# A change to a kernel

A Trainium2 kernel in raw Bass. Each change is traced through the code before it is run; then its result is given, and at the end why.

## The inputs

The reference program's inputs, by name, type and shape:

~~~text
L0_attn_x: float32 [2, 2048, 256]
L0_attn_rms_w: float32 [256]
L0_attn_Wf_w: float32 [256, 256]
L0_attn_Wf_b: float32 [256]
L0_attn_Wzg_w: float32 [256, 256]
L0_attn_Wz_w: float32 [256, 256]
L0_attn_Wga_w: float32 [256, 256]
L0_attn_Wgb_w: float32 [256, 256]
L0_attn_Wout_w: float32 [256, 256]
L0_attn_Wout_b: float32 [256]
L0_ffn_Wr: float32 [256, 4]
L0_ffn_br: float32 [4]
L0_ffn_Wg: float32 [4, 256, 1024]
L0_ffn_Wu: float32 [4, 256, 1024]
L0_ffn_Wd: float32 [4, 1024, 256]
L1_attn_W_in: float32 [1024, 256]
L1_attn_conv_w: float32 [512, 4]
L1_attn_conv_b: float32 [512]
L1_attn_W_x: float32 [160, 512]
L1_attn_W_dt: float32 [512, 128]
L1_attn_b_dt: float32 [512]
L1_attn_A_log: float32 [512, 16]
L1_attn_D: float32 [512]
L1_attn_W_out: float32 [256, 512]
L1_attn_b_out: float32 [256]
L1_ffn_weight: float32 [256, 256]
L1_ffn_bias: float32 [256]
~~~

## The kernel

This version passes the check below. Parts that the changes do not touch are left out, as marked.

~~~python
from contextlib import ExitStack
import concourse.bass as bass
from concourse import mybir
P = 128
B, T, D = 2, 2048, 256
KB = D // P
TILES = B * T // P
TPC = 4
CH = TPC * P
CPB = T // CH
CHUNKS = B * CPB
TPB = T // P
S0 = 256
SB = S0 // P
NE, FF = 4, 1024
FB = FF // P
# ... lines 17 to 22 stand in the diff
EPS = 1e-5
# ... lines 24 to 29 left out
U32 = mybir.dt.uint32
# ... lines 31 to 39 left out
def build(nc, a, out):
    with ExitStack() as ctx:
        def sem(name):
# ... lines 43 to 52 stand in the diff
        w_x = sb(ctx, "w_x", [P, DB, DR + SPLIT + DS])
# ... lines 54 to 61 left out
        dest_u = sb(ctx, "dest_u", [P, TILES], U32)
        top_w = sb(ctx, "top_w", [P, TILES])
        idx4 = sb(ctx, "idx4", [P, TPC], U32)
        neg_half = sb(ctx, "neg_half", [P, TILES])
        l0 = ExitStack()
        x_sb = sb(l0, "x_sb", [P, TILES, D])
# ... lines 68 to 73 left out
        bias_f = sb(l0, "bias_f", [PARTS, 3 * D + PARTS])
# ... lines 75 to 81 stand in the diff
        tmp0 = sb(l0, "tmp0", [P, 4, TILES])
        rstd0 = sb(l0, "rstd0", [P, TILES])
        rr0 = sb(l0, "rr0", [P, TILES])
        rt = sb(l0, "rt", [P, 8, TILES, NE])
# ... lines 86 to 92 stand in the diff
        z_sb = sb(l0, "z_sb", [P, SB, CH], BF16)
        og_sb = sb(l0, "og_sb", [P, SB, CH], BF16)
        h_sb = sb(l0, "h_sb", [P, SB, CH], BF16)
        gated = sb(l0, "gated", [P, SB, CH], BF16)
        carry0 = sb(l0, "carry0", [P, SB], BF16)
# ... lines 98 to 111 stand in the diff
        l0.close()
        l1 = ExitStack()
# ... lines 114 to 122 left out
        x1 = [sb(l1, f"x1_{b}", [P, TPC, D]) for b in range(B)]
        carry1 = [sb(l1, f"carry1_{b}", [P, DS, DB]) for b in range(B)]
        dbu = [sb(l1, f"dbu{i}", [P, DB, CH]) for i in range(2)]
        hst = [sb(l1, f"hst{i}", [P, DB, CH]) for i in range(STATE_BUFS)]
# ... lines 127 to 141 stand in the diff
        ld_small = sem("ld_small")
# ... lines 143 to 146 left out
        zero_set = sem("zero_set")
        pool_passed = sem("pool_passed")
        sp_passed = sem("sp_passed")
        zero_filled = sem("zero_filled")
# ... lines 151 to 174 left out
        mix_added = sem("mix_added")
# ... lines 176 to 182 stand in the diff
        silu_ready = sem("silu_ready")
        hid_ready = sem("hid_ready")
        hid_turned = sem("hid_turned")
# ... lines 186 to 207 stand in the diff
        soft_ready = sem("soft_ready")
# ... lines 209 to 227 left out
        out_ready = sem("out_ready")
# ... lines 229 to 234 left out
        def wait_past(eng, semaphore, value):
            if not isinstance(value, int) or value > 0:
                eng.wait_ge(semaphore, value)
        @block.sync
        def _(sp):
            half = TILES // 2
            for i in range(2):
                for q in range(4):
                    lo = i * half + q * half // 4
                    sp.dma_start(x_sb[:, lo:lo + half // 4, :], a["x"][:, lo:lo + half // 4, :]).then_inc(ld_x[i], 16)
            for t, name in ((cols0, "cols0"), (w_r, "w_r"), (tri, "tri"), (small, "small"), (bias_f, "bias_f"),
                            (ident, "ident")):
# ... lines 247 to 291 stand in the diff
                sp.dma_start(out[:, bass.ds(b * TPB + j * TPC, TPC), :], o_st[:]).then_inc(stored, 16)
            def store_c(q):
                sp.wait_ge(m_free, group(q - 1, G_BC) + 1)
                sp.sem_inc(sp_passed, 1)
                sp.dma_start(c_rows[bass.ds(q, 1), :, :], bc_rows[DS:2 * DS, :]).then_inc(c_stored, 16)
            def load_c(q, m):
                if m == 0:
                    sp.wait_ge(c_stored, 16 * q + 16)
                    sp.sem_inc(sp_passed, 1)
# ... lines 301 to 308 left out
            def scan(q, b, j, ahead, before):
                for m in range(DS // 2):
                    load_c(q, m)
                    if m == 0 and ahead is not None:
                        load_chunk(q + 1, 1 - b, ahead)
                    if m == 5 and before:
# ... lines 315 to 321 stand in the diff
            with sp.Fori(1, CPB - 1) as j:
# ... lines 323 to 326 left out
            store_chunk(CHUNKS - 1, 1, CPB - 1)
# ... lines 328 to 334 stand in the diff
            pool.wait_ge(set_done, 3)
            first, second = slice(0, TILES // 2), slice(TILES // 2, TILES)
            for k, (dst, src, part) in enumerate(((rstd0, 0, first), (rstd0, 0, second), (rr0, 1, slice(0, TILES)))):
                pool.wait_ge(stats_ready, k + 1)
                pool.tensor_tensor(dst[:, part], tmp0[:, src, part], neg_half[:, part],
                                   ALU.pow).then_inc(rstd_ready, 1)
            pool.wait_ge(zero_filled, 16 * (ROWS // TPC))
            with pool.Fori(0, CHUNKS) as c:
                pool.wait_ge(st_ready, c + 1)
                pool.sem_inc(pool_passed, 1)
                for i in range(TPC):
                    pool.indirect_dma_start(
# ... lines 347 to 365 stand in the diff
# ... lines 366 to 370 left out
            def result(q, b, h):
                two = slice(2 * h, 2 * h + 2)
# ... lines 373 to 385 stand in the diff
                        gate_y(q - 1)
                    pool.wait_ge(carry_done, g + 1)
                    pool.wait_ge(c_loaded[n // 2 % 2], 64 * q + 16 * (n // 4 + 1))
                    h = hst[n % STATE_BUFS]
                    c = c_bc[:, n % STATE_BUFS, :].unsqueeze(1).broadcast_to([P, DB, CH])
                    pool.tensor_tensor(h[:], h[:], c, ALU.mult).then_inc(hc_ready, 1)
                    if n in (6, 7) and before:
# ... lines 393 to 410 stand in the diff
            def turn_normed(c, u):
                wait_past(act, logits_ready, c - 1)
                for k in range(KB):
                    act.wait_ge(xn_turned, KB * c + k + 1)
                    act.copy(normedT[u][:, k, :], bank[2 * u + k][:]).then_inc(xnT_ready, 1)
# ... lines 416 to 427 left out
            def mixer(c, ahead):
                for s in range(SB):
# ... lines 430 to 435 left out
                    act.activation(sg_z[:, s, :], bank[2 + PROJ_ZG][:], ACT.Sigmoid).then_inc(sig_ready, 1)
                    act.wait_ge(proj_ready, r + PROJ_GA + 1)
                    act.activation(sg_a[:, s, :], bank[2 + PROJ_GA][:], ACT.Sigmoid).then_inc(sig_ready, 1)
                if ahead:
                    turn_inputs(c + 1)
            act.wait_ge(zero_filled, 16 * (ROWS // TPC))
            turn_inputs(0)
            mixer(0, True)
            with act.Fori(1, CHUNKS - 1) as c:
                mixer(c, True)
            mixer(CHUNKS - 1, False)
            def turn_in(j):
                act.wait_ge(xg_turned, j + 1)
                act.copy(xgT, bank[0][:, 0:D]).then_inc(xgT_ready, 1)
            def gate(j, half):
                act.wait_ge(up_ready, 2 * j + half + 1)
                act.activation(silu_g[:, half, :], bank[1 + 2 * half][:], ACT.Silu).then_inc(silu_ready, 1)
            def turn_hidden(j, half):
                act.wait_ge(hid_turned, 2 * j + half + 1)
                act.copy(hidT[:, half * FB // 2:(half + 1) * FB // 2, :], bank[5 + half][:]).then_inc(hidT_ready, 1)
            act.wait_ge(ld_w1, 16 * 7)
# ... lines 457 to 462 stand in the diff
            act.wait_ge(bw_turned, 1)
# ... lines 464 to 477 stand in the diff
            act.wait_ge(layer0_done, 5)
# ... lines 479 to 490 stand in the diff
                    act.activation(g_silu[:], g_silu[:], ACT.Silu).then_inc(gates_ready, 1)
# ... lines 492 to 494 left out
            def x_half(t, d):
                M = take(t, G_X + d)
                act.wait_ge(v_pre, PRE_STEPS * (t + 1) + PRE_HALO)
                act.copy(xpad[:, d, KC - 1:], M[:]).then_inc(m_free, 1)
# ... lines 499 to 563 left out
            def scan(q, b, j, before):
                ahead = j is not None
                for n in range(DS):
                    g = DS * q + n
                    for d in range(DB):
                        u = DB * g + d
                        if n == 0 and d == 0:
                            act.wait_ge(delta_ready, q + 1)
                        act.wait_ge(scan_done, u + 1)
                        act.activation(dA[:, d, :], delta[b][:, d, :], ACT.Exp,
                                       scale=negA[:, d, n:n + 1]).then_inc(dA_ready, 1)
                        if d == 1:
# ... lines 576 to 583 stand in the diff
            scan(1, 1, 1, True)
            with act.Fori(1, CPB - 1) as j:
                for b in range(B):
# ... lines 587 to 593 stand in the diff
        def _(v):
            steps = [0]
            def then(ins):
                steps[0] += 1
                ins.then_inc(v0, 1)
                v.wait_ge(v0, steps[0])
            def statistics(i):
# ... lines 601 to 617 left out
                v.tensor_scalar(tmp0[:, 0, part], var, EPS, None, ALU.add).then_inc(stats_ready, 1)
            def normed_tiles(c, u):
# ... lines 620 to 626 stand in the diff
# ... lines 627 to 668 left out
            def per_expert(x):
# ... lines 670 to 676 stand in the diff
                                 per_expert(br), ALU.add))
            then(v.tensor_reduce(rs[:, 0, :], logits, AX_X, ALU.max))
            v.tensor_tensor(shift, logits, per_tile(rs[:, 0, :]), ALU.subtract).then_inc(shifted, 1)
# ... lines 680 to 703 left out
            then(v.scalar_tensor_tensor(cum, per_expert(start), float(P), cum, ALU.mult, ALU.add))
# ... lines 705 to 710 stand in the diff
                                 start[0:1, 1:NE].unsqueeze(1).broadcast_to([1, n_slot, NE - 1]), ALU.is_ge))
            then(v.tensor_reduce(eidf[:, :, NE - 1], ef, AX_X, ALU.add))
            v.tensor_copy(eid[:], eidf[:, :, NE - 1]).then_inc(eid_ready, 1)
            def mixer(c, b, ahead):
# ... lines 715 to 720 left out
# ... lines 721 to 728 stand in the diff
# ... lines 729 to 748 left out
                for h in range(2):
                    v.wait_ge(mix_ready, 2 * c + h + 1)
                    if h == 0:
# ... lines 752 to 758 stand in the diff
# ... lines 759 to 772 left out
            v.tensor_tensor(bw_t[:], bw_t[:], bw_w, ALU.add).then_inc(bw_ready, 1)
            v.wait_ge(ld_w1, 16 * 7)
            v.tensor_copy(pick[:], pick_f[:]).then_inc(pick_ready, 1)
            def hidden(j, half):
# ... lines 777 to 802 stand in the diff
# ... lines 803 to 807 left out
# ... lines 808 to 843 stand in the diff
                        d = 2 * pair + i
# ... lines 845 to 851 stand in the diff
            def low_part(q, b):
                v.wait_ge(b_high, q + 1)
                low = b_split[b][SPLIT:SPLIT + DS, :]
                v.tensor_tensor(low, shared(G_BC)[SPLIT:SPLIT + DS, :], low.bitcast(F32),
                                ALU.subtract).then_inc(m_free, 1)
# ... lines 857 to 873 stand in the diff
                        v.tensor_copy(halo[1 - b][:], xpad[:, :, CH:CH + KC - 1])
# ... lines 875 to 892 left out
            def result(q, b):
                for h in range(2):
                    two = slice(2 * h, 2 * h + 2)
# ... lines 896 to 904 stand in the diff
                                    bank[4 + n % 2][:].unsqueeze(1).broadcast_to([P, DB, CH]), ALU.mult
# ... lines 906 to 908 left out
                for n in range(DS):
# ... lines 910 to 916 left out
                    for d in range(DB):
                        u = DB * g + d
                        v.wait_ge(dA_ready, u + 1)
                        v.tensor_tensor_scan(h[:, d, :], dA[:, d, :], dbu[n % 2][:, d, :],
                                             carry1[b][:, n, d:d + 1], ALU.mult, ALU.add).then_inc(scan_done, 1)
# ... lines 922 to 943 stand in the diff
        @block.tensor
        def _(pe):
# ... lines 946 to 1022 left out
            mixer(CHUNKS - 1, False)
# ... lines 1024 to 1033 stand in the diff
                    pe.wait_ge(xgT_ready, j + 1)
                for n, w in enumerate((w_g, w_u)):
                    for k in range(KB):
                        ins = pe.matmul(bank[1 + 2 * half + n][:], xgT[:, k, :],
                                        w[:, bass.ds(e * (KB * FF) + (k * FF + half * HALF), HALF)],
                                        start=(k == 0), stop=(k == KB - 1))
                ins.then_inc(up_ready, 1)
            def turn_hidden(j, half):
                pe.wait_ge(hid_ready, 2 * j + half + 1)
                for i in range(FB // 2):
                    ins = pe.transpose(bank[5 + half][:, i * P:(i + 1) * P], hid[:, half, i * P:(i + 1) * P],
                                       ident[:])
# ... lines 1046 to 1052 stand in the diff
                    ins = pe.matmul(bank[7][:, 0:D], hidT[:, i, :], w_d[:, bass.ds(e * (FB * D) + i * D, D)],
                                    start=(i == 0), stop=(i == FB - 1))
# ... lines 1055 to 1087 stand in the diff
                wait_past(pe, m_free, group(turn, g) - 1)
                return shared(g)
            def skip(turn, g, n):
                wait_past(pe, m_free, group(turn, g))
# ... lines 1092 to 1098 stand in the diff
                ins.then_inc(m_full, 1)
# ... lines 1100 to 1163 left out
            def spread(q, b, n):
                g = DS * q + n
                if n == 0:
                    pe.wait_ge(m_free, group(q - 1, G_BC) + 1)
                wait_past(pe, dbu_ready, g - 1)
                pe.matmul(bank[4 + n % 2][:], pick[:, n:n + 1].broadcast_to([2 * SPLIT, P]), b_split[b][:],
                          start=True, stop=True).then_inc(b_spread, 1)
# ... lines 1171 to 1181 left out
            def scan(q, b, ahead, before):
                for n in range(DS):
                    if n + 2 < DS:
                        spread(q, b, n + 2)
                    elif ahead:
                        spread(q + 1, 1 - b, n + 2 - DS)
                    for half in range(2):
                        slot(q, b, 2 * n + half, ahead, True, before)
                        blocks = range(half * DB // 2, (half + 1) * DB // 2)
                        if n >= LAG:
                            add_up(q, n - LAG, blocks)
                        elif before:
                            add_up(q - 1, DS + n - LAG, blocks)
# ... lines 1195 to 1211 left out
# ... lines 1212 to 1218 stand in the diff
# ... lines 1219 to 1225 left out
    def spread(r):
        r = np.asarray(r)
        return np.broadcast_to(r, (P, *r.shape))
    wt = [rows(np.asarray(w).T) for w in (L0_attn_Wf_w, L0_attn_Wzg_w, L0_attn_Wz_w, L0_attn_Wga_w, L0_attn_Wgb_w)]
# ... lines 1230 to 1235 stand in the diff
        "x": rows(np.asarray(L0_attn_x).reshape(B * T, D)),
# ... lines 1237 to 1243 stand in the diff
# ... lines 1244 to 1257 left out
    ins, aps = {}, {}
# ... lines 1259 to 1267 left out
~~~

## The check

Each version is built for the chip and then run in the instruction-level simulator with its race detector on. The run must end, and the outputs must be finite and agree with the reference within bounds. A version can fail by a data race, a semaphore race, a deadlock, NaN or inf, wrong values, a read of memory that it has not written, or a refusal by the build. The simulator fills memory that was never written with NaN and refuses most reads of bytes that still belong to an earlier tile. The race detector takes semaphore waits and drains, with what follows from them, as order. Queue order serves between TensorE's matmuls and transposes, except in the row-tile case below; on another engine it does not order a compute instruction's write after an earlier compute instruction's read, whatever the distance. It also counts as data races, when nothing orders them, two engines on one PSUM bank and 32-partition quadrant, reads included; two matmuls from different row tiles of one tiling mode into one bank and quadrant; and two Pool instructions in which different Q7 cores both read or both write the same 16 partitions, the cores being counted from each operand's start partition. A wait on an engine's compute instruction covers its earlier compute instructions. Most reads of SBUF or PSUM bytes last written under another tensor's name are refused, padding included.

## Change 1, to the kernel above

~~~diff
--- before.py
+++ after.py
@@ -17,6 +17,11 @@
 HALF = FF // 2
 SLOTS = TILES + NE - 1
 ROWS = SLOTS + 1
+FILL = 3
+WIDE = D + 2
+TOKENS = B * T
+XG_BUFS = 4
+POST_BUFS = 3
 DI, DS, DR, KC = 512, 16, 128, 4
 DB = DI // P
 XR = DR + 2 * DS
@@ -43,10 +48,12 @@
             return ctx.enter_context(nc.semaphore(name))
         def sb(stack, name, shape, dt=F32):
             return stack.enter_context(nc.sbuf_tensor(name, shape, dt))
-        sorted_x = nc.dram_tensor("sorted_x", (ROWS * P, D), F32).ap()
-        sorted_y = nc.dram_tensor("sorted_y", (SLOTS * P, D), F32).ap()
+        sorted_x = nc.dram_tensor("sorted_x", (ROWS * P, WIDE), F32).ap()
         c_rows = nc.dram_tensor("c_rows", (CHUNKS, DS, CH), F32).ap()
-        mixed = nc.dram_tensor("mixed", (P, TILES, D), F32).ap()
+        x_mix = nc.dram_tensor("x_mix", (TOKENS, 2 * D), F32).ap()
+        x1_xn = nc.dram_tensor("x1_xn", (TOKENS, 2 * D), F32).ap()
+        x_mix_t = x_mix.rearrange("(p t) d -> p t d", p=P)
+        x1_xn_t = x1_xn.rearrange("(p t) d -> p t d", p=P)
         ident = sb(ctx, "ident", [P, P])
         ones = sb(ctx, "ones", [P, P])
         w_in = sb(ctx, "w_in", [P, KB, 2 * DI])
@@ -75,7 +82,7 @@
         cols0 = sb(l0, "cols0", [P, 2, 2])
         w_r = sb(l0, "w_r", [P, KB, NE])
         tri = sb(l0, "tri", [P, P])
-        small = sb(l0, "small", [P, 2 * NE + TILES + SLOTS + 1])
+        small = sb(l0, "small", [P, 2 * NE + 2 * TILES + SLOTS + 1])
         st0 = sb(l0, "st0", [P, TILES, 6])
         mean0 = sb(l0, "mean0", [P, TILES])
         var0 = sb(l0, "var0", [P, TILES])
@@ -86,7 +93,8 @@
         rs = sb(l0, "rs", [P, 8, TILES])
         eidf = sb(l0, "eidf", [1, SLOTS + 1, NE])
         eid = sb(l0, "eid", [1, SLOTS + 1], I32)
-        xn_st = sb(l0, "xn_st", [P, TPC, D])
+        xn_st = sb(l0, "xn_st", [P, TPC, WIDE])
+        id_u = sb(l0, "id_u", [P, TILES], U32)
         xr_st = sb(l0, "xr_st", [P, TPC, D])
         xT = sb(l0, "xT", [P, KB, CH])
         f_sb = sb(l0, "f_sb", [P, SB, CH], BF16)
@@ -98,14 +106,24 @@
         sg_z = sb(l0, "sg_z", [P, SB, CH])
         sg_a = sb(l0, "sg_a", [P, SB, CH])
         mix_st = rt[:].rearrange("p k t e -> p (k t e)").rearrange("p (t d) -> p t d", d=D)
-        zeros = sg_a[:].rearrange("p s c -> p (s c)").rearrange("p (t d) -> p t d", d=D)
+        empty = sg_a[:].rearrange("p s c -> p (s c)")[:, 0:FILL * WIDE].rearrange("p (t d) -> p t d", d=WIDE)
         normed_st, normedT = [xn_st, xr_st], [xT, sg_z]
         wo_r = f_sb[:].bitcast(F32).rearrange("p s c -> p (s c)").rearrange("p (s d) -> p s d", s=SB)
         xgT = f_sb[:].bitcast(F32).rearrange("p s c -> p (s c)")[:, 0:KB * P].rearrange("p (k t) -> p k t", k=KB)
         silu_g, hid = sg_z, sg_a
-        xg = og_sb[:].bitcast(F32)
+        free0 = x_sb[:].rearrange("p t d -> p (t d)")
+        xg = free0[:, 0:XG_BUFS * WIDE].rearrange("p (u d) -> p u d", d=WIDE)
+        at = XG_BUFS * WIDE
+        xm_in = free0[:, at:at + POST_BUFS * 2 * D].rearrange("p (u d) -> p u d", d=2 * D)
+        at += POST_BUFS * 2 * D
+        row1 = free0[:, at:at + POST_BUFS * 2 * D].rearrange("p (u d) -> p u d", d=2 * D)
+        at += POST_BUFS * 2 * D
+        ye = free0[:, at:at + 2 * D].rearrange("p (u d) -> p u d", d=D)
+        at += 2 * D
+        st_e = free0[:, at:at + POST_BUFS * 6].rearrange("p (u d) -> p u d", d=6)
+        at += POST_BUFS * 6
+        mv_e = free0[:, at:at + POST_BUFS * 4].rearrange("p (u d) -> p u d", d=4)
         hidT = xT[:].rearrange("p k c -> p (k c)").rearrange("p (f t) -> p f t", t=P)
-        ye = h_sb[:].bitcast(F32)
         bw_w, bw_t = gated[:].bitcast(F32), wo_f
         bw_a = sb(l0, "bw_a", [P, KB])
         pick_f = sb(l0, "pick_f", [2 * SPLIT, DS])
@@ -127,15 +145,11 @@
         c_bc = sb(l1, "c_bc", [P, STATE_BUFS, CH])
         soft = sb(l1, "soft", [P, DB, CH])
         y_fin = sb(l1, "y_fin", [P, DB, CH])
-        yg = sb(l1, "yg", [P, TPC, D])
         dA = sb(l1, "dA", [P, DA_BUFS, CH])
         x_ld = soft[:, 0:2, :].rearrange("p a c -> p (a c)").rearrange("p (t d) -> p t d", d=D)
-        mix1 = soft[:, 2:4, :].rearrange("p a c -> p (a c)").rearrange("p (t d) -> p t d", d=D)
         xn2T = [sb(l1, f"xn2T{b}", [P, KB, CH]) for b in range(B)]
         dt_sb = sb(l1, "dt_sb", [P, CH])
         o_st = sb(l1, "o_st", [P, TPC, D])
-        st1 = sb(l1, "st1", [P, TPC, 6])
-        ln1 = sb(l1, "ln1", [P, 8, TPC])
         l1.close()
         bank = [ctx.enter_context(nc.psum_tensor(f"bank{i}", [P, 512], F32)) for i in range(8)]
         ld_x = [sem(f"ld_x{i}") for i in range(2)]
@@ -176,7 +190,14 @@
         mix_stored = sem("mix_stored")
         scattered = sem("scattered")
         eid_ready = sem("eid_ready")
-        xg_loaded = [sem(f"xg_loaded{i}") for i in range(2)]
+        xg_loaded = [sem(f"xg_loaded{i}") for i in range(XG_BUFS)]
+        xm_fetched = [sem(f"xm_fetched{i}") for i in range(POST_BUFS)]
+        row_scattered = [sem(f"row_scattered{i}") for i in range(POST_BUFS)]
+        x_copied = sem("x_copied")
+        x1_made = sem("x1_made")
+        v_post = sem("v_post")
+        var_ready = sem("var_ready")
+        row_ready = sem("row_ready")
         xg_turned = sem("xg_turned")
         xgT_ready = sem("xgT_ready")
         up_ready = sem("up_ready")
@@ -186,22 +207,16 @@
         hidT_ready = sem("hidT_ready")
         down_ready = sem("down_ready")
         ye_ready = sem("ye_ready")
-        ye_stored = [sem(f"ye_stored{i}") for i in range(2)]
         bw_ready = sem("bw_ready")
         bw_turned = sem("bw_turned")
         bwT_ready = sem("bwT_ready")
         layer0_done = sem("layer0_done")
-        x_in = sem("x_in")
-        idx_ready = sem("idx_ready")
-        y_in = sem("y_in")
-        y_silu = sem("y_silu")
+        xn2_in = sem("xn2_in")
+        x1_in = sem("x1_in")
         v_pre = sem("v_pre")
-        var1_ready = sem("var1_ready")
         rstd1_ready = sem("rstd1_ready")
-        xn2_ready = sem("xn2_ready")
         m_full = sem("m_full")
         m_free = sem("m_free")
-        x1_kept = sem("x1_kept")
         tap_ready = sem("tap_ready")
         conv_ready = sem("conv_ready")
         xc_ready = sem("xc_ready")
@@ -247,45 +262,43 @@
                 sp.dma_start(t[:], a[name]).then_inc(ld_small, 16)
             sp.dma_start(w0[:], a["w0"]).then_inc(ld_w0, 16)
             sp.dma_start(wo_f[:], a["wo"]).then_inc(ld_w0, 16)
-            sp.wait_ge(zero_set, 1)
-            for s in range(0, ROWS, TPC):
-                sp.dma_start(sorted_x[s * P:(s + TPC) * P, :].rearrange("(n p) d -> p n d", p=P),
-                             zeros).then_inc(zero_filled, 16)
+            sp.wait_ge(zero_set, 2)
+            for s in range(0, ROWS, FILL):
+                sp.dma_start(sorted_x[s * P:(s + FILL) * P, :].rearrange("(n p) d -> p n d", p=P),
+                             empty).then_inc(zero_filled, 16)
             for t, name in ((w_g, "w_g"), (w_u, "w_u"), (w_d, "w_d")):
                 sp.dma_start(t[:], a[name]).then_inc(ld_moe, 16)
             for t, name in ((w_in, "w_in"), (w_x, "w_x"), (w_dt, "w_dt"), (w_out, "w_out"),
                             (cols1, "cols1"), (negA, "a_log"), (pick_f, "pick")):
                 sp.dma_start(t[:], a[name]).then_inc(ld_w1, 16)
+            sp.dma_start(x_mix_t[:, :, 0:D], x_sb[:]).then_inc(x_copied, 16)
             with sp.Fori(0, CHUNKS) as c:
                 sp.wait_ge(mix_added, 2 * c + 2)
-                sp.dma_start(mixed[:, bass.ds(c * TPC, TPC), :], mix_st).then_inc(mix_stored, 16)
+                sp.dma_start(x_mix_t[:, bass.ds(c * TPC, TPC), D:2 * D], mix_st).then_inc(mix_stored, 16)
             sp.wait_ge(mix_ready, 2 * CHUNKS)
             sp.dma_start(bw_w, a["bw_w"]).then_inc(ld_bw, 16)
             sp.wait_ge(scattered, 16 * TILES)
-            def load(j, u):
-                sp.dma_start(xg[:, u, :], sorted_x[bass.ds(j * P, P), :]).then_inc(xg_loaded[u], 16)
-            def store(j, u):
-                sp.wait_ge(ye_ready, j + 1)
-                sp.dma_start(sorted_y[bass.ds(j * P, P), :], ye[:, u, :]).then_inc(ye_stored[u], 16)
-            load(0, 0)
-            load(1, 1)
-            with sp.Fori(0, (SLOTS - 1) // 2) as jj:
-                for u in range(2):
-                    j = 2 * jj + u
-                    sp.wait_ge(xg_turned, j + 1)
-                    load(j + 2, u)
-                    store(j, u)
-            store(SLOTS - 1, 0)
-            sp.wait_ge(mix_stored, 16 * CHUNKS)
-            sp.wait_ge(ye_stored[0], 16 * ((SLOTS + 1) // 2))
-            sp.wait_ge(ye_stored[1], 16 * (SLOTS // 2))
+            sp.wait_ge(x_copied, 16)
+            def load(j):
+                sp.dma_start(xg[:, j % XG_BUFS, :], sorted_x[j * P:(j + 1) * P, :]).then_inc(xg_loaded[j % XG_BUFS], 16)
+            for j in range(XG_BUFS):
+                load(j)
+            for j in range(XG_BUFS, SLOTS):
+                gone = j - XG_BUFS
+                sp.wait_ge(row_scattered[gone % POST_BUFS], 16 * (gone // POST_BUFS + 1))
+                load(j)
+            for j in range(SLOTS - POST_BUFS, SLOTS):
+                sp.wait_ge(row_scattered[j % POST_BUFS], 16 * (j // POST_BUFS + 1))
             sp.sem_inc(layer0_done, 1)
             sp.wait_ge(layer0_done, 5)
             def load_chunk(q, b, j):
                 wait_past(sp, delta_ready, q)
                 sp.sem_inc(sp_passed, 1)
-                sp.dma_start(x_ld, a["x"][:, bass.ds(b * TPB + j * TPC, TPC), :]).then_inc(x_in, 16)
-                sp.dma_start(mix1, mixed[:, bass.ds(b * TPB + j * TPC, TPC), :]).then_inc(x_in, 16)
+                sp.dma_start(x_ld, x1_xn_t[:, bass.ds(b * TPB + j * TPC, TPC), D:2 * D]).then_inc(xn2_in, 16)
+            def load_x1(q, b, j):
+                wait_past(sp, out_ready, 2 * (q - 1))
+                sp.sem_inc(sp_passed, 1)
+                sp.dma_start(x1[b][:], x1_xn_t[:, bass.ds(b * TPB + j * TPC, TPC), 0:D]).then_inc(x1_in, 16)
             def store_chunk(q, b, j):
                 sp.wait_ge(out_ready, 2 * q + 2)
                 sp.sem_inc(sp_passed, 1)
@@ -315,7 +328,10 @@
                         store_chunk(q - 1, 1 - b, before[0])
                     if m == 6 and ahead is not None:
                         store_c(q + 1)
+                    if m == 7 and ahead is not None:
+                        load_x1(q + 1, 1 - b, ahead)
             load_chunk(0, 0, 0)
+            load_x1(0, 0, 0)
             store_c(0)
             scan(0, 0, 0, 0, None)
             scan(1, 1, 0, 1, (0,))
@@ -328,7 +344,8 @@
             sp.wait_ge(stored, 16 * CHUNKS)
         @block.gpsimd
         def _(pool):
-            pool.memset(zeros, 0.0).then_inc(zero_set, 1)
+            pool.memset(empty[:, :, 0:D + 1], 0.0).then_inc(zero_set, 1)
+            pool.memset(empty[:, :, D + 1:D + 2].bitcast(U32), TOKENS).then_inc(zero_set, 1)
             pool.memset(neg_half[:], -0.5).then_inc(set_done, 1)
             pool.memset(ones[:], 1.0).then_inc(set_done, 1)
             pool.memset(ones_b[:], 1.0).then_inc(set_done, 1)
@@ -347,19 +364,33 @@
                         sorted_x[:], bass.IndirectOffsetOnAxis(idx4[:, i:i + 1], 0), xn_st[:, i, :], None,
                     ).then_inc(scattered, 16)
             pool.wait_ge(scattered, 16 * TILES)
+            def row_id(j):
+                return bass.IndirectOffsetOnAxis(xg[:, j % XG_BUFS, D + 1:D + 2].bitcast(U32), 0)
+            def fetch(j):
+                pool.wait_ge(xg_loaded[j % XG_BUFS], 16 * (j // XG_BUFS + 1))
+                if j >= POST_BUFS:
+                    pool.wait_ge(x1_made, j - POST_BUFS + 1)
+                pool.indirect_dma_start(xm_in[:, j % POST_BUFS, :], None, x_mix[:], row_id(j), bounds_check=TOKENS - 1,
+                                        oob_is_err=False).then_inc(xm_fetched[j % POST_BUFS], 16)
+            def rstd(j):
+                u = j % POST_BUFS
+                pool.wait_ge(var_ready, j + 1)
+                pool.tensor_tensor(mv_e[:, u, 3:4], mv_e[:, u, 2:3], neg_half[:, 0:1], ALU.pow).then_inc(rstd1_ready, 1)
+            def scatter(j):
+                pool.wait_ge(row_ready, j + 1)
+                pool.indirect_dma_start(x1_xn[:], row_id(j), row1[:, j % POST_BUFS, :], None, bounds_check=TOKENS - 1,
+                                        oob_is_err=False).then_inc(row_scattered[j % POST_BUFS], 16)
+            pool.wait_ge(mix_stored, 16 * CHUNKS)
+            pool.wait_ge(x_copied, 16)
+            for j in range(SLOTS + 2):
+                if j < SLOTS:
+                    fetch(j)
+                if 1 <= j <= SLOTS:
+                    rstd(j - 1)
+                if j >= 2:
+                    scatter(j - 2)
             pool.sem_inc(layer0_done, 1)
             pool.wait_ge(layer0_done, 5)
-            def fetch_experts(q):
-                pool.wait_ge(idx_ready, q + 1)
-                wait_past(pool, x1_kept, q)
-                pool.sem_inc(pool_passed, 1)
-                for i in range(TPC):
-                    pool.indirect_dma_start(
-                        yg[:, i, :], None, sorted_y[:], bass.IndirectOffsetOnAxis(idx4[:, i:i + 1], 0),
-                    ).then_inc(y_in, 16)
-            def rstd(q):
-                pool.wait_ge(var1_ready, q + 1)
-                pool.tensor_tensor(ln1[:, 5, :], ln1[:, 4, :], neg_half[:, 0:TPC], ALU.pow).then_inc(rstd1_ready, 1)
             def make_du(q, b):
                 pool.wait_ge(delta_ready, q + 1)
                 pool.tensor_tensor(du[b][:], delta[b][:], xc[b][:], ALU.mult).then_inc(du_ready, 1)
@@ -373,13 +404,12 @@
                 pool.wait_ge(m_free, group(q + 1, G_OUT + h) + 1)
                 pool.tensor_tensor(o_st[:, two, :], o_st[:, two, :], g_silu[:, two, :], ALU.mult).then_inc(out_mul, 1)
                 pool.wait_ge(out_mul, 2 * q + h + 1)
+                pool.wait_ge(x1_in, 16 * q + 16)
                 pool.tensor_tensor(o_st[:, two, :], o_st[:, two, :], x1[b][:, two, :], ALU.add).then_inc(out_ready, 1)
             def prepare(q, b, n):
-                if n == 0:
-                    rstd(q)
                 if n == 12:
                     make_du(q, b)
-            def scan(q, b, ahead, fetch, before):
+            def scan(q, b, ahead, before):
                 for n in range(DS):
                     g = DS * q + n
                     if n == 2 and before:
@@ -393,18 +423,13 @@
                         result(q - 1, 1 - b, n - 6)
                     if ahead:
                         prepare(q + 1, 1 - b, n)
-                    if n == 11 and fetch:
-                        fetch_experts(q + 2)
-            fetch_experts(0)
-            rstd(0)
-            fetch_experts(1)
-            scan(0, 0, True, True, False)
-            scan(1, 1, True, True, True)
+            scan(0, 0, True, False)
+            scan(1, 1, True, True)
             with pool.Fori(1, CPB - 1) as j:
                 for b in range(B):
-                    scan(B * j + b, b, True, True, True)
-            scan(CHUNKS - 2, 0, True, False, True)
-            scan(CHUNKS - 1, 1, False, False, True)
+                    scan(B * j + b, b, True, True)
+            scan(CHUNKS - 2, 0, True, True)
+            scan(CHUNKS - 1, 1, False, True)
         @block.scalar
         def _(act):
             act.wait_ge(ld_small, 16 * 6)
@@ -457,6 +482,12 @@
             act.activation(negA[:], negA[:], ACT.Exp).then_inc(a_pre, 1)
             act.wait_ge(a_pre, 1)
             act.mul(negA[:], negA[:], -1.0).then_inc(a_pre, 1)
+            def silu_out(j):
+                act.wait_ge(down_ready, j + 1)
+                if j >= 2:
+                    act.wait_ge(x1_made, j - 1)
+                act.activation(ye[:, j % 2, :], bank[7][:, 0:D], ACT.Silu,
+                               scale=xg[:, j % XG_BUFS, D:D + 1]).then_inc(ye_ready, 1)
             turn_in(0)
             gate(0, 0)
             gate(0, 1)
@@ -464,14 +495,16 @@
             act.copy(bwT[:], bank[7][:].rearrange("p (k o) -> p k o", k=KB)).then_inc(bwT_ready, 1)
             turn_in(1)
             turn_hidden(0, 0)
-            with act.Fori(0, SLOTS - 1) as jj:
-                j = jj + 1
+            for j in range(1, SLOTS):
                 gate(j, 0)
                 turn_hidden(j - 1, 1)
                 gate(j, 1)
-                turn_in(j + 1)
+                if j + 1 < SLOTS:
+                    turn_in(j + 1)
                 turn_hidden(j, 0)
+                silu_out(j - 1)
             turn_hidden(SLOTS - 1, 1)
+            silu_out(SLOTS - 1)
             act.wait_ge(a_pre, 2)
             act.wait_ge(bwT_ready, 1)
             act.sem_inc(layer0_done, 1)
@@ -479,12 +512,7 @@
             def take(turn, g):
                 act.wait_ge(m_full, group(turn, g) + 1)
                 return shared(g)
-            def silus(q, b, j, prepares, gates):
-                if prepares:
-                    act.wait_ge(y_in, 64 * (q + 1) + 64)
-                    for i in range(TPC):
-                        act.activation(yg[:, i, :], yg[:, i, :], ACT.Silu,
-                                       scale=top_w[:, bass.ds((1 - b) * TPB + j * TPC + i, 1)]).then_inc(y_silu, 1)
+            def silus(q, gates):
                 if gates:
                     act.wait_ge(m_free, group(q - 1, G_GATE) + 2)
                     act.activation(z_silu[:], z_silu[:], ACT.Silu).then_inc(gates_ready, 1)
@@ -576,8 +604,7 @@
                             slot(q, b, 2 * n, ahead, True, before)
                     slot(q, b, 2 * n + 1, ahead, True, before)
                     if n == 0:
-                        silus(q, b, j, ahead, before)
-            silus(-1, 1, 0, True, False)
+                        silus(q, before)
             for k in range(2 * DS):
                 slot(-1, 1, k, True, False, False)
             scan(0, 0, 0, False)
@@ -587,7 +614,7 @@
                     scan(B * j + b, b, j + b, True)
             scan(CHUNKS - 2, 0, CPB - 1, True)
             scan(CHUNKS - 1, 1, None, True)
-            silus(CHUNKS, 0, None, False, True)
+            silus(CHUNKS, True)
             for h in range(2):
                 raw_out(CHUNKS, h)
         @block.vector
@@ -620,7 +647,7 @@
                 wait_past(v, xn_turned, KB * (c - 1))
                 for i in range(TPC):
                     t = c * TPC + i
-                    v.tensor_scalar(normed_st[u][:, i, :], x_sb[:, bass.ds(t, 1), :], mean0[:, bass.ds(t, 1)],
+                    v.tensor_scalar(normed_st[u][:, i, 0:D], x_sb[:, bass.ds(t, 1), :], mean0[:, bass.ds(t, 1)],
                                     rstd0[:, bass.ds(t, 1)], ALU.subtract, ALU.mult).then_inc(xn_ready, 1)
             statistics(0)
             v.wait_ge(rstd_ready, 1)
@@ -670,7 +697,8 @@
                 return x.unsqueeze(1).broadcast_to([P, TILES, NE])
             br, prio = small[:, 0:NE], small[:, NE:2 * NE]
             steps128 = small[:, 2 * NE:2 * NE + TILES]
-            slot_no = small[0:1, 2 * NE + TILES:]
+            slot_no = small[0:1, 2 * NE + TILES:2 * NE + TILES + SLOTS + 1]
+            ids = small[:, 2 * NE + TILES + SLOTS + 1:]
             logits, shift, ex, eq, oh, tot, cum = (rt[:, k] for k in range(7))
             v.wait_ge(logits_ready, CHUNKS)
             then(v.tensor_tensor(logits, bank[7][:, 0:TILES * NE].rearrange("p (t e) -> p t e", e=NE),
@@ -705,6 +733,7 @@
             then(v.tensor_tensor(cum, cum, oh, ALU.mult))
             then(v.tensor_reduce(rs[:, 7, :], cum, AX_X, ALU.add))
             then(v.tensor_copy(dest_u[:], rs[:, 7, :]))
+            then(v.tensor_copy(id_u[:], ids))
             n_slot = SLOTS + 1
             ef = eidf[:, :, 0:NE - 1]
             then(v.tensor_tensor(ef, slot_no.unsqueeze(2).broadcast_to([1, n_slot, NE - 1]),
@@ -721,8 +750,10 @@
                 wait_past(v, mix_added, 2 * c)
                 for i in range(TPC):
                     t = c * TPC + i
-                    v.tensor_scalar(xn_st[:, i, :], x_sb[:, bass.ds(t, 1), :], mean0[:, bass.ds(t, 1)],
+                    v.tensor_scalar(xn_st[:, i, 0:D], x_sb[:, bass.ds(t, 1), :], mean0[:, bass.ds(t, 1)],
                                     rstd0[:, bass.ds(t, 1)], ALU.subtract, ALU.mult)
+                v.tensor_copy(xn_st[:, :, D], top_w[:, bass.ds(c * TPC, TPC)])
+                v.tensor_copy(xn_st[:, :, D + 1].bitcast(U32), id_u[:, bass.ds(c * TPC, TPC)])
                 v.tensor_copy(idx4[:], dest_u[:, bass.ds(c * TPC, TPC)]).then_inc(st_ready, 1)
                 for s in range(SB):
                     r = 10 * c + 5 * s
@@ -752,7 +783,7 @@
                         wait_past(v, mix_stored, 16 * c)
                     v.tensor_tensor(mix_st[:, 2 * h:2 * h + 2, :],
                                     bank[7 - h][:].rearrange("p (t d) -> p t d", d=D),
-                                    xn_st[:, 2 * h:2 * h + 2, :], ALU.add).then_inc(mix_added, 1)
+                                    xn_st[:, 2 * h:2 * h + 2, 0:D], ALU.add).then_inc(mix_added, 1)
             for b in range(B):
                 wait_past(v, gated_ready, SB * CPB * b)
                 v.memset(carry0[:], 0.0).then_inc(carry_set, 1)
@@ -777,26 +808,38 @@
                 v.wait_ge(silu_ready, 2 * j + half + 1)
                 v.tensor_tensor(hid[:, half, :], silu_g[:, half, :], bank[2 + 2 * half][:],
                                 ALU.mult).then_inc(hid_ready, 1)
-            def result(j, u, waits):
-                v.wait_ge(down_ready, j + 1)
-                if waits is not None:
-                    v.wait_ge(ye_stored[u], waits)
-                v.tensor_copy(ye[:, u, :], bank[7][:, 0:D]).then_inc(ye_ready, 1)
+            def residual(j):
+                u = j % POST_BUFS
+                x1_e, made = row1[:, u, 0:D], 3 * j
+                v.wait_ge(ye_ready, j + 1)
+                v.wait_ge(xm_fetched[j % POST_BUFS], 16 * (j // POST_BUFS + 1))
+                if j >= POST_BUFS:
+                    v.wait_ge(row_scattered[u], 16 * (j // POST_BUFS))
+                v.tensor_tensor(x1_e, ye[:, j % 2, :], xm_in[:, u, D:2 * D], ALU.mult).then_inc(v_post, 1)
+                v.wait_ge(v_post, made + 1)
+                v.tensor_tensor(x1_e, x1_e, xm_in[:, u, 0:D], ALU.add).then_inc(x1_made, 1)
+                v.wait_ge(x1_made, j + 1)
+                v.bn_stats(st_e[:, u, :], x1_e).then_inc(v_post, 1)
+                v.wait_ge(v_post, made + 2)
+                v.bn_aggr(mv_e[:, u, 0:2], st_e[:, u, :]).then_inc(v_post, 1)
+                v.wait_ge(v_post, made + 3)
+                v.tensor_scalar(mv_e[:, u, 2:3], mv_e[:, u, 1:2], EPS, None, ALU.add).then_inc(var_ready, 1)
+            def normed_row(j):
+                u = j % POST_BUFS
+                v.wait_ge(rstd1_ready, j + 1)
+                v.tensor_scalar(row1[:, u, D:2 * D], row1[:, u, 0:D], mv_e[:, u, 0:1], mv_e[:, u, 3:4], ALU.subtract,
+                                ALU.mult).then_inc(row_ready, 1)
             hidden(0, 0)
             hidden(0, 1)
-            hidden(1, 0)
-            hidden(1, 1)
-            result(0, 0, None)
-            hidden(2, 0)
-            hidden(2, 1)
-            result(1, 1, None)
-            with v.Fori(0, (SLOTS - 3) // 2) as jj:
-                for u in range(2):
-                    j = 3 + 2 * jj + u
-                    hidden(j, 0)
-                    hidden(j, 1)
-                    result(j - 1, u, 16 * (jj + 1))
-            result(SLOTS - 1, (SLOTS - 1) % 2, 16 * ((SLOTS - 1) // 2))
+            for j in range(1, SLOTS):
+                hidden(j, 0)
+                hidden(j, 1)
+                residual(j - 1)
+                if j >= 2:
+                    normed_row(j - 2)
+            residual(SLOTS - 1)
+            normed_row(SLOTS - 2)
+            normed_row(SLOTS - 1)
             v.wait_ge(pick_ready, 1)
             v.wait_ge(bw_ready, 1)
             v.sem_inc(layer0_done, 1)
@@ -808,36 +851,8 @@
             v.wait_ge(scan_set, 6)
             def at(q, step):
                 return PRE_STEPS * q + step
-            def places(q, b, j):
-                wait_past(v, y_in, 64 * q)
-                v.tensor_copy(idx4[:], dest_u[:, bass.ds(b * TPB + j * TPC, TPC)]).then_inc(idx_ready, 1)
-            def residual(q, b):
+            def carry_halo(q, b):
                 v.tensor_copy(xpad[:, :, 0:KC - 1], halo[b][:]).then_inc(v_pre, 1)
-                v.wait_ge(x_in, 32 * q + 32)
-                v.wait_ge(y_silu, TPC * q + TPC)
-                v.tensor_tensor(yg[:], yg[:], mix1, ALU.mult).then_inc(v_pre, 1)
-                v.wait_ge(v_pre, at(q, 2))
-                v.tensor_tensor(yg[:], x_ld, yg[:], ALU.add).then_inc(v_pre, 1)
-                v.wait_ge(v_pre, at(q, 3))
-                for i in range(TPC):
-                    v.bn_stats(st1[:, i, :], yg[:, i, :]).then_inc(v_pre, 1)
-                v.wait_ge(v_pre, at(q, 7))
-                me, qe, mo, qo = (st1[:, :, k] for k in (1, 2, 4, 5))
-                v.tensor_tensor(ln1[:, 0, :], me, mo, ALU.add)
-                v.tensor_tensor(ln1[:, 1, :], me, mo, ALU.subtract)
-                v.tensor_tensor(ln1[:, 2, :], qe, qo, ALU.add).then_inc(v_pre, 1)
-                v.wait_ge(v_pre, at(q, 8))
-                v.tensor_scalar(ln1[:, 3, :], ln1[:, 0, :], 0.5, None, ALU.mult)
-                v.scalar_tensor_tensor(ln1[:, 1, :], ln1[:, 1, :], 0.25, ln1[:, 1, :], ALU.mult, ALU.mult)
-                v.tensor_scalar(ln1[:, 2, :], ln1[:, 2, :], 1.0 / D, EPS, ALU.mult, ALU.add).then_inc(v_pre, 1)
-                v.wait_ge(v_pre, at(q, 9))
-                v.tensor_tensor(ln1[:, 4, :], ln1[:, 2, :], ln1[:, 1, :], ALU.add).then_inc(var1_ready, 1)
-            def normed(q):
-                v.wait_ge(rstd1_ready, q + 1)
-                for i in range(TPC):
-                    ins = v.tensor_scalar(x_ld[:, i, :], yg[:, i, :], ln1[:, 3, i:i + 1], ln1[:, 5, i:i + 1],
-                                          ALU.subtract, ALU.mult)
-                ins.then_inc(xn2_ready, 1)
             def conv(q, b, pair):
                 for k in range(1, KC):
                     for i in range(2):
@@ -845,7 +860,7 @@
                         if k == 1:
                             v.wait_ge(tap_ready, DB * q + d + 1)
                         else:
-                            v.wait_ge(v_pre, at(q, 9 + 2 * ((KC - 2) * pair + k - 2) + i + 1))
+                            v.wait_ge(v_pre, at(q, PRE_HALO + 2 * ((KC - 2) * pair + k - 2) + i + 1))
                         v.scalar_tensor_tensor(soft[:, d, :], xpad[:, d, k:k + CH], cols1[:, d, k:k + 1],
                                                soft[:, d, :], ALU.mult, ALU.add
                                                ).then_inc(v_pre if k < KC - 1 else conv_ready, 1)
@@ -857,17 +872,10 @@
             def make_delta(q, b):
                 v.wait_ge(soft_ready, q + 1)
                 v.tensor_tensor(delta[b][:], delta[b][:], soft[:], ALU.add).then_inc(delta_ready, 1)
-            def keep_x1(q, b):
-                wait_past(v, out_ready, 2 * (q - 1))
-                v.tensor_copy(x1[b][:], yg[:]).then_inc(x1_kept, 1)
             def slot(q, b, k, ahead, before):
                 if ahead:
-                    if k == 19:
-                        keep_x1(q + 1, 1 - b)
                     if k == 2:
-                        residual(q + 1, 1 - b)
-                    if k == 4:
-                        normed(q + 1)
+                        carry_halo(q + 1, 1 - b)
                     if k in (12, 13):
                         conv(q + 1, 1 - b, k - 12)
                     if k == 15:
@@ -896,9 +904,10 @@
                     v.wait_ge(m_free, group(q + 1, G_OUT + h) + 1)
                     v.tensor_tensor(o_st[:, two, :], o_st[:, two, :], g_silu[:, two, :], ALU.mult).then_inc(out_mul, 1)
                     v.wait_ge(out_mul, 2 * q + h + 1)
+                    v.wait_ge(x1_in, 16 * q + 16)
                     v.tensor_tensor(o_st[:, two, :], o_st[:, two, :], x1[b][:, two, :],
                                     ALU.add).then_inc(out_ready, 1)
-            def scan(q, b, ahead, before, fetch_j):
+            def scan(q, b, ahead, before):
                 def inputs(n):
                     v.wait_ge(b_spread, DS * q + n + 1)
                     v.tensor_tensor(dbu[n % 2][:], du[b][:],
@@ -922,22 +931,18 @@
                     v.wait_ge(scan_done, DA_BUFS + DB * g + DB)
                     v.tensor_copy(carry1[b][:, n, :], h[:, :, CH - 1]).then_inc(carry_done, 1)
                     slot(q, b, 2 * n + 1, ahead, before)
-                    if n == 10 and fetch_j is not None:
-                        places(q + 2, b, fetch_j)
             v.sem_inc(scan_done, DA_BUFS)
-            places(0, 0, 0)
             for k in range(2 * DS):
                 slot(-1, 1, k, True, False)
-            places(1, 1, 0)
             v.wait_ge(delta_ready, 1)
             v.tensor_tensor(du[0][:], delta[0][:], xc[0][:], ALU.mult).then_inc(du_ready, 1)
-            scan(0, 0, True, False, 1)
-            scan(1, 1, True, True, 1)
+            scan(0, 0, True, False)
+            scan(1, 1, True, True)
             with v.Fori(1, CPB - 1) as j:
                 for b in range(B):
-                    scan(B * j + b, b, True, True, j + 1)
-            scan(CHUNKS - 2, 0, True, True, None)
-            scan(CHUNKS - 1, 1, False, True, None)
+                    scan(B * j + b, b, True, True)
+            scan(CHUNKS - 2, 0, True, True)
+            scan(CHUNKS - 1, 1, False, True)
             add_skip(CHUNKS - 1, 1)
             gate_y(CHUNKS - 1)
             result(CHUNKS - 1, 1)
@@ -1024,10 +1029,10 @@
             pe.wait_ge(ld_moe, 48)
             pe.wait_ge(eid_ready, 1)
             pe.wait_ge(mix_added, 2 * CHUNKS)
-            def turn_in(j, u, loads):
-                pe.wait_ge(xg_loaded[u], 16 * loads)
+            def turn_in(j):
+                pe.wait_ge(xg_loaded[j % XG_BUFS], 16 * (j // XG_BUFS + 1))
                 for k in range(KB):
-                    ins = pe.transpose(bank[0][:, k * P:(k + 1) * P], xg[:, u, k * P:(k + 1) * P], ident[:])
+                    ins = pe.transpose(bank[0][:, k * P:(k + 1) * P], xg[:, j % XG_BUFS, k * P:(k + 1) * P], ident[:])
                 ins.then_inc(xg_turned, 1)
             def up(j, e, half):
                 if half == 0:
@@ -1046,7 +1051,7 @@
                 ins.then_inc(hid_turned, 1)
             def down(j, e):
                 pe.wait_ge(hidT_ready, 2 * j + 2)
-                if isinstance(j, int) and j == 0:
+                if j == 0:
                     pe.wait_ge(bwT_ready, 1)
                 wait_past(pe, ye_ready, j)
                 for i in range(FB):
@@ -1055,33 +1060,29 @@
                 ins.then_inc(down_ready, 1)
             def expert(j):
                 return pe.value_load(eid[0:1, bass.ds(j, 1)], min_val=0, max_val=NE - 1)
-            turn_in(0, 0, 1)
-            e0 = expert(0)
-            up(0, e0, 0)
-            up(0, e0, 1)
+            turn_in(0)
+            e = expert(0)
+            up(0, e, 0)
+            up(0, e, 1)
             pe.wait_ge(bw_ready, 1)
             for k in range(KB):
                 for o in range(KB):
                     ins = pe.transpose(bank[7][:, k * D + o * P:k * D + (o + 1) * P],
                                        bw_t[:, o, k * P:(k + 1) * P], ident[:])
             ins.then_inc(bw_turned, 1)
-            turn_in(1, 1, 1)
+            turn_in(1)
             turn_hidden(0, 0)
-            def pair(jj):
-                for u in range(2):
-                    j = 1 + 2 * jj + u
-                    e = expert(j)
-                    up(j, e, 0)
-                    turn_hidden(j - 1, 1)
-                    up(j, e, 1)
-                    turn_in(j + 1, u, jj + 2)
-                    down(j - 1, expert(j - 1))
-                    turn_hidden(j, 0)
-            pair(0)
-            with pe.Fori(1, (SLOTS - 1) // 2) as jj:
-                pair(jj)
+            for j in range(1, SLOTS):
+                before, e = e, expert(j)
+                up(j, e, 0)
+                turn_hidden(j - 1, 1)
+                up(j, e, 1)
+                if j + 1 < SLOTS:
+                    turn_in(j + 1)
+                down(j - 1, before)
+                turn_hidden(j, 0)
             turn_hidden(SLOTS - 1, 1)
-            down(SLOTS - 1, expert(SLOTS - 1))
+            down(SLOTS - 1, e)
             pe.sem_inc(layer0_done, 1)
             pe.wait_ge(layer0_done, 5)
             def claim(turn, g):
@@ -1092,7 +1093,7 @@
                 pe.sem_inc(m_full, n)
                 pe.sem_inc(m_free, n)
             def turn_xn2(t, k):
-                pe.wait_ge(xn2_ready, t + 2)
+                pe.wait_ge(xn2_in, 16 * (t + 2))
                 M = claim(t, G_XNT + k)
                 for i in range(TPC):
                     ins = pe.transpose(M[:, i * P:(i + 1) * P], x_ld[:, i, k * P:(k + 1) * P], ident[:])
@@ -1212,7 +1213,7 @@
 L0_SB = 5
 L0_STEPS = SB * L0_SB
 PRE_HALO = 1
-PRE_STEPS = 9 + DB * (KC - 2)
+PRE_STEPS = PRE_HALO + DB * (KC - 2)
 def kernel(L0_attn_x, L0_attn_rms_w, L0_attn_Wf_w, L0_attn_Wf_b, L0_attn_Wzg_w, L0_attn_Wz_w, L0_attn_Wga_w,
            L0_attn_Wgb_w, L0_attn_Wout_w, L0_attn_Wout_b, L0_ffn_Wr, L0_ffn_br, L0_ffn_Wg, L0_ffn_Wu, L0_ffn_Wd,
            L1_attn_W_in, L1_attn_conv_w, L1_attn_conv_b, L1_attn_W_x, L1_attn_W_dt, L1_attn_b_dt, L1_attn_A_log,
@@ -1230,6 +1231,7 @@
     experts = [np.stack([rows(np.asarray(w)[e]) for e in range(NE)], 1).reshape(P, -1)
                for w in (L0_ffn_Wg, L0_ffn_Wu, L0_ffn_Wd)]
     consts = np.concatenate([np.arange(NE, 0, -1), P * np.arange(TILES), np.arange(SLOTS + 1)]).astype(np.float32)
+    ids = (np.arange(P)[:, None] * TILES + np.arange(TILES)).astype(np.float32)
     w_xT = np.asarray(L1_attn_W_x).T
     w_xT = np.concatenate([w_xT, w_xT[:, DR:DR + DS]], 1)
     arrays = {
@@ -1237,7 +1239,7 @@
         "cols0": np.stack([rows(L0_attn_rms_w), rows(L0_attn_Wf_b)], 2),
         "w_r": rows(L0_ffn_Wr),
         "tri": np.triu(np.ones((P, P), np.float32), 1),
-        "small": np.concatenate([spread(L0_ffn_br), spread(consts)], 1),
+        "small": np.concatenate([spread(L0_ffn_br), spread(consts), ids], 1),
         "bias_f": np.concatenate([np.broadcast_to(np.concatenate([np.asarray(c) for c in (
             L0_attn_Wout_b, L1_ffn_bias, L1_attn_b_out)]), (PARTS, 3 * D)), np.eye(PARTS, dtype=np.float32)], 1),
         "ident": np.eye(P, dtype=np.float32),
~~~

### Trace

1. The diff in order.
 - Constants: FILL=3, WIDE=258, TOKENS=4096, XG_BUFS=4, POST_BUFS=3.
 - DRAM: sorted_x rows widen to 258. sorted_y and mixed go; x_mix and x1_xn (4096 x 512) arrive, with views by token p*TILES+t.
 - small grows by TILES columns, xn_st to WIDE, id_u is new. zeros becomes `empty`, the first 3*258 floats of sg_a. xg, xm_in, row1, ye, st_e and mv_e move into x_sb.
 - l1 loses yg, mix1, st1 and ln1. Semaphores: xg_loaded is now four; xm_fetched, row_scattered, x_copied, x1_made, v_post, var_ready, row_ready, xn2_in and x1_in are new.
 - SP: the fill loop steps by FILL, x is copied to x_mix, loads are unrolled, load_x1 is new.
 - Pool: two memsets, fetch/rstd/scatter per slot; fetch_experts is removed.
 - Act: silu_out per slot. Vector: weight and id columns, residual and normed_row. PE: expert loop unrolled, turn_xn2 waits on xn2_in. PRE_STEPS becomes 1+DB*(KC-2).

2. Space inside x_sb. It has 32*256 = 8192 floats per partition. xg ends at 1032, xm_in at 2568, row1 at 4104, ye at 4616, st_e at 4634, mv_e at 4646. Everything fits, and all stay under the name x_sb. `empty` needs 774 floats of sg_a's 1024. Persistent l0 growth is 32 + 128 + 128 bytes, which is small.

3. Do the first xg loads overwrite x_sb while it is read? SP waits `mix_ready, 2 * CHUNKS`, `scattered, 16 * TILES` and `x_copied, 16`. The scatters follow st_ready, whose increment comes after Vector's reads of x_sb in that chunk, and x_copied covers the DMA read. Closed by those three waits as far as the printed lines reach.

4. Padding rows. Pool sets columns 0..256 to zero and column 257 to 4096; fetch and scatter pass bounds_check 4095 with oob_is_err=False, so such rows are skipped. xm_in for those rows still holds x values written under x_sb, hence finite; the weight column is 0, so ye is silu(0)=0. Nothing unwritten is read.

5. The fill itself, by hand. ROWS = SLOTS + 1 = 35 + 1 = 36. `for s in range(0, ROWS, FILL)` gives s = 0, 3, ..., 33: 12 DMAs, each `.then_inc(zero_filled, 16)`, so the total is 192. SP first waits `zero_set, 2`, matching the two memsets. Previously the loop stepped by TPC=4 and made 9 DMAs, total 144.

6. Who waits on zero_filled? Pool, before the scatter loop: `pool.wait_ge(zero_filled, 16 * (ROWS // TPC))`. Act, before turn_inputs(0): `act.wait_ge(zero_filled, 16 * (ROWS // TPC))`. Neither line is in the diff. Their value is 16 * (36 // 4) = 144. All 12 fills are issued by SP with no wait between them, so all may be in flight together. Does 144 then mean fills 0..8 are done? The Trainium skill's page "DMA: Bandwidth & Descriptors" says completion is not FIFO per issuing engine and that two in-flight DMAs sharing a semaphore can fill each other's count. So 144 can be reached by many mixtures of the 192 increments, and three fills' worth may be outstanding.

7. What follows behind those waits? Act goes on to `act.activation(sg_a[:, s, :], ...)`, over the bytes of `empty` that a late fill still reads. Pool scatters xn_st rows into sorted_x, which a late fill may overwrite with zeros and the id 4096. Is there another order? SP's later x_copied is not waited on before these, and the mix stores give no completion of the fills to Act or Pool before their first accesses. No printed line supplies it. The memory accesses are thus unordered as well, but they come after the waits.

8. Expert pipeline. fetch(j) waits x1_made j-2, i.e. residual(j-3). xg slot j%4 is reloaded after row_scattered of slot j-4: for j=4, scatter 0 at count 16; for j=34, gone=30, 30%3=0, count 176. Scatter follows row_ready, which follows PE's transpose, Act's silu and Pool's fetch of that slot. Residual(j) waits row_scattered[u] at 16*(j//3) before rewriting row1. Counts per u have one DMA outstanding. Closed.

9. Deadlock there? Act turn_in(j+1) needs PE turn_in(j+1), needing load j+1, needing scatter j-3, which needs normed_row(j-3), issued by Vector in trip j-1. PE down(j-1) comes after up(j,1); silu_out(j-1) waits x1_made j-2, given by residual(j-3). No cycle. v_post runs 3j+1..3j+3, but made+3 counts the bn_aggr increment: increments per residual are the multiply, bn_stats and bn_aggr, so 3. Consistent.

10. Layer 1. load_chunk's `delta_ready, q` follows consumption of the previous xn2_in. For load_x1(q+1), the wait is `out_ready, 2 * q`: result(q-1) waited `x1_in, 16 * (q - 1) + 16`, covering loads 0..q-1 only. No printed wait on `x1_in` covers load q before load q+1 is issued, at m == 7 of scan q. Possibly a second place of the same kind, much later in the run.

11. Forecast. The zero_filled wait of 144 against 192 unordered increments is met first, on every schedule in the sense of order. A detector checking semaphores should object that different increments can meet the wait; the data races on sg_a and sorted_x lie directly behind and are the alternative report.

Verdict before the run: it fails with a semaphore race (chance of passing: 4 in 100).

### Result

The version failed with a data race.

~~~text
RaceCondition: Single-core race (core 0)
READ(x_sb) without proper synchronization with prior op WRITE(x_sb) that updates ld_x0 to 16, but this READ only waited on ld_x0 >= 0. Both are SDMA packets (numbered per (queue, engine) ring, over the whole run, in the order their producers registered them): prior is packets on HWDGE queue of SP (qSPDynamicHW) engines 0,1,2,3,4,5,6,7,8,9,10,11,12,13,14,15 (#0 on engine 0); current is packets on HWDGE queue of SP (qSPDynamicHW) engines 0,1,2,3,4,5,6,7,8,9,10,11,12,13,14,15 (#38 on engine 0): same ring (engine 0), but no packet from #0 up to (not including) #38 carries DMB, and a bit on the lat [cut]
Prior Instruction I-52 :  SP DMACopy out=[dt.float32@x_sb_set:[[8192, 128], [1, 1024]]] in=[dt.float32@in_x_set:[[8192, 128], [1, 1024]]] queue=qSPDynamicHW mode=Copy oob_is_err=True cce_op=AluOpType.bypass single_packet=False ant_dge_precooked=True  update:S[ld_x0]+=16
Current Instruction I-91 :  SP DMACopy out=[dt.float32@x_mix_set:[[512, 4096], [1, 1], [1, 256]]] in=[dt.float32@x_sb_set:[[8192, 128], [256, 32], [1, 256]]] queue=qSPDynamicHW mode=Copy oob_is_err=True cce_op=AluOpType.bypass single_packet=False ant_dge_precooked=False  update:S[x_copied]+=16
~~~

## Trying a fix

The message pairs I-52, an SP load that writes 1024 floats per partition of `x_sb` and raises `ld_x0` by 16, with I-91, the new copy from `x_sb` to `x_mix`. The read has waited on `ld_x0` only for 0; the packets, #0 and #38, share a ring, which does not order a read after an earlier write. The message is cut there. The change added `sp.dma_start(x_mix_t[:, :, 0:D], x_sb[:])`; SP's only wait after the loads is `zero_set`, which Pool's memsets raise. Four DMAs raise each of the two `ld_x` semaphores, so SP must wait for 64 on both. One count that mixes DMAs in flight, step 6, needs mending: `zero_filled` must reach 16 * (ROWS // FILL) = 192; `load_x1` is also made to wait for the previous load.

~~~diff
--- before.py
+++ after.py
@@ -272,4 +272,6 @@
                             (cols1, "cols1"), (negA, "a_log"), (pick_f, "pick")):
                 sp.dma_start(t[:], a[name]).then_inc(ld_w1, 16)
+            for i in range(2):
+                sp.wait_ge(ld_x[i], 16 * 4)
             sp.dma_start(x_mix_t[:, :, 0:D], x_sb[:]).then_inc(x_copied, 16)
             with sp.Fori(0, CHUNKS) as c:
@@ -298,4 +300,5 @@
             def load_x1(q, b, j):
                 wait_past(sp, out_ready, 2 * (q - 1))
+                wait_past(sp, x1_in, 16 * q)
                 sp.sem_inc(sp_passed, 1)
                 sp.dma_start(x1[b][:], x1_xn_t[:, bass.ds(b * TPB + j * TPC, TPC), 0:D]).then_inc(x1_in, 16)
@@ -356,5 +359,5 @@
                 pool.tensor_tensor(dst[:, part], tmp0[:, src, part], neg_half[:, part],
                                    ALU.pow).then_inc(rstd_ready, 1)
-            pool.wait_ge(zero_filled, 16 * (ROWS // TPC))
+            pool.wait_ge(zero_filled, 16 * (ROWS // FILL))
             with pool.Fori(0, CHUNKS) as c:
                 pool.wait_ge(st_ready, c + 1)
@@ -464,5 +467,5 @@
                 if ahead:
                     turn_inputs(c + 1)
-            act.wait_ge(zero_filled, 16 * (ROWS // TPC))
+            act.wait_ge(zero_filled, 16 * (ROWS // FILL))
             turn_inputs(0)
             mixer(0, True)
~~~

With 64 on both `ld_x` semaphores all eight loads have landed before the copy reads `x_sb`. 192 counts all twelve fills, and `x1_in` at 16 * q orders each load's increments after the earlier ones. Every added wait is on DMAs that were issued earlier, so no cycle arises. The remaining risk lies in what the first race hid: the 35 unrolled expert steps with their value loads, the indirect DMAs with bounds, and left-out lines. A pass is likely. Chance of passing: 74 in 100.

The patched version passed the check.

The pass confirms that the `ld_x` waits cure the reported race; this version was not run on a chip. The `zero_filled` counts and the `x1_in` wait were tested only together with it, so the run proves neither of them, and that `zero_filled` "needs mending" rests on the code. SP now holds the copy, and what it issues later, until `x_sb` has landed, and each x1 load until the previous one has.

## Why change 1 failed

By the Trainium skill's "DMA: Bandwidth & Descriptors", descriptors start in ring order, but only the full completion count shows that a write has landed. Before the change the printed SP code never read `x_sb`.

On a chip the order is not guaranteed either, and stale x could enter `x_mix`. Harm is unclear: the skill page saw no stale read once five or more packets lay between, and calls that an observation, not a guarantee. Not run.

The trace in hindsight. Step 3 is where the race was missed. Its answer holds for the question it put, but it visited the copy and asked only whether later loads overwrite `x_sb` while it is read, and closed with "x_copied covers the DMA read". That the copy's source had already landed was assumed.

Steps 5 to 7 recount correctly: 12 fills give 192, while two unchanged waits still ask for 144. That second fault is likely real. The patched version removes it, but no run shows it alone. Step 11 was wrong to forecast it, with a semaphore race, as the first objection.

Step 10's doubt about the count on `x1_in` rests on the printed lines, which show no wait on `x1_in` between the loads. The patched version adds one. No run reported that count.

Step 4 errs in a detail. `xm_in` is reused from slot 3 on, so a padding row there may hold what an earlier slot fetched from `x_mix`; that is finite too.

To carry over. When a change adds a DMA that reads what earlier DMAs write, look for a wait on the full completion count of every such write, or another wait or a drain from which its completion follows, made before the new DMA is issued, by the issuing engine or by an engine it has since waited for; sharing their queue is no order.
